# A change to a kernel

A Trainium2 kernel in raw Bass. Each change is traced through the code before it is run; then its result is given, and at the end why.

## The inputs

From the reference program:

~~~python
kernel_name = 'mk_seq_preln_d4_jaxref_r8_49b393'
~~~

The reference program's inputs, by name, type and shape:

~~~text
L0_attn_x: float32 [2, 512, 256]
L0_attn_Wq: float32 [256, 2048]
L0_attn_bq: float32 [2048]
L0_attn_Wk: float32 [256, 2048]
L0_attn_bk: float32 [2048]
L0_attn_Wv: float32 [256, 2048]
L0_attn_bv: float32 [2048]
L0_attn_Wo: float32 [2048, 256]
L0_attn_bo: float32 [256]
L0_ffn_router: float32 [256, 8]
L0_ffn_w_up_gate: float32 [8, 256, 352]
L0_ffn_w_down: float32 [8, 176, 256]
L0_ffn_shared_w_up_gate: float32 [256, 1408]
L0_ffn_shared_w_down: float32 [704, 256]
L1_attn_ln1_w: float32 [256]
L1_attn_ln1_b: float32 [256]
L1_attn_ln2_w: float32 [256]
L1_attn_ln2_b: float32 [256]
L1_attn_time_decay: float32 [256]
L1_attn_time_first: float32 [256]
L1_attn_tmk: float32 [256]
L1_attn_tmv: float32 [256]
L1_attn_tmr: float32 [256]
L1_attn_Wk: float32 [256, 256]
L1_attn_Wv: float32 [256, 256]
L1_attn_Wr: float32 [256, 256]
L1_attn_Wo: float32 [256, 256]
L1_attn_cmk: float32 [256]
L1_attn_cmr: float32 [256]
L1_attn_Wck: float32 [1024, 256]
L1_attn_Wcv: float32 [256, 1024]
L1_attn_Wcr: float32 [256, 256]
L1_ffn_wg: float32 [256, 8]
L1_ffn_fc1_w: float32 [8, 256, 1024]
L1_ffn_fc1_b: float32 [8, 1024]
L1_ffn_fc2_w: float32 [8, 1024, 256]
L1_ffn_fc2_b: float32 [8, 256]
L2_attn_norm_w: float32 [256]
L2_attn_in_proj_w: float32 [1024, 256]
L2_attn_conv_w: float32 [512, 1, 4]
L2_attn_conv_b: float32 [512]
L2_attn_x_proj_w: float32 [33, 512]
L2_attn_dt_w: float32 [512, 1]
L2_attn_dt_b: float32 [512]
L2_attn_A_log: float32 [512, 16]
L2_attn_D_param: float32 [512]
L2_attn_out_proj_w: float32 [256, 512]
L2_ffn_w_gate_up: float32 [2048, 256]
L2_ffn_w_proj: float32 [256, 1024]
L3_attn_wq: float32 [256, 256]
L3_attn_wk: float32 [256, 64]
L3_attn_wv: float32 [256, 64]
L3_attn_wo: float32 [256, 256]
L3_ffn_Wr: float32 [16, 256]
L3_ffn_bias: float32 [16]
L3_ffn_Wg: float32 [16, 256, 128]
L3_ffn_Wu: float32 [16, 256, 128]
L3_ffn_Wd: float32 [16, 128, 256]
L3_ffn_sWg: float32 [256, 128]
L3_ffn_sWu: float32 [256, 128]
L3_ffn_sWd: float32 [128, 256]
~~~

## The kernel

This version passes the check below. Parts that the changes do not touch are left out, as marked.

~~~python
from contextlib import ExitStack
import concourse.bass as bass
from concourse import mybir
import numpy as np
F32 = mybir.dt.float32
F32R = mybir.dt.float32r
BF16 = mybir.dt.bfloat16
U32 = mybir.dt.uint32
ALU = mybir.AluOpType
ACT = mybir.ActivationFunctionType
AX = mybir.AxisListType
P = 128
BATCH, SEQ, DM = 2, 512, 256
TOK = BATCH * SEQ
TT = TOK // P
KT = DM // P
ST = SEQ // P
# ... lines 18 to 30 left out
    def step(self, ins):
        ins.then_inc(self.sem, 1)
        self.n = self.n + 1
    def sync(self):
        self.eng.wait_ge(self.sem, self.n)
def build(nc, t, out):
    ctx = ExitStack()
    with ctx:
        def sb(name, shape, dt=F32):
            return fixed.take(name, shape, dt)
        def sem(name):
            return ctx.enter_context(nc.semaphore(name))
        psum = ctx.enter_context(nc.psum_tensor("psum", [P, 8, 512], F32))
        bank = [psum[:, i, :] for i in range(8)]
        class Region:
            def __init__(self, start, size):
                self.start, self.at, self.end = start, start, start + size
            def take(self, name, shape, dt=F32):
                here = self.at
                self.at += (int(np.prod(shape[1:])) * mybir.dt.size(dt) + 31) // 32 * 32
                assert self.at <= self.end, (name, self.at - self.start)
                return nc.alloc_sbuf_tensor_at(name, shape, dt, offset=here)
            def fresh(self):
                return Region(self.start, self.end - self.start)
# ... lines 55 to 57 left out
        w_odd = Region(w_even.end, 52 * 1024 + 128)
        work = Region(w_odd.end, nc.sbuf_usable_end - w_odd.end)
        def early(n, least):
            return isinstance(n, int) and n < least
        ident = sb("ident", [P, P])
# ... lines 63 to 72 left out
        before = sb("before", [P, P], BF16)
# ... lines 74 to 78 left out
        xnT = sb("xnT", [P, KT, TOK])
# ... lines 80 to 88 left out
        s_cols_mm = sem("columns_turned")
        s_cols = sem("columns_ready")
# ... lines 91 to 93 left out
        s_turn = sem("ln_feature_tile_turned")
        s_xT0 = sem("ln_feature_tile0_ready")
        s_xT1 = sem("ln_feature_tile1_ready")
        s_out = sem("output_stored")
# ... lines 98 to 123 left out
        s_exp = sem("a0_exp_done")
        s_inv = sem("a0_reciprocal_ready")
        s_prob = sem("a0_prob_ready")
        s_pT_mm = sem("a0_prob_turned")
        s_pT0, s_pT1 = sem("a0_probT_s0_ready"), sem("a0_probT_rest_ready")
        s_o_mm = sem("a0_pv_product")
# ... lines 130 to 136 stand in the diff
        TERMS = [(k, *parts) for k in range(KT) for parts in PARTS]
        routings = Count()
        routing_sems = [sem("router_loaded"), sem("router_product"), sem("logit_difference_ready"), sem("logit_exp_ready"),
                        sem("choice_ready"), sem("positions_product"), sem("weights_of_tokens_ready")]
        s_g_high, s_g_low = sem("gated_weights_high_ready"), sem("gated_weights_low_ready")
        s_xhi = sem("x_high_ready")
        s_xlo = sem("x_low_ready")
        s_hT_low = sem("gated_hiddenT_low_ready")
        def to_split(g):
            pieces = [(g.gu[:, k], g.gu_parts[0][:, k], g.gu_parts[1][:, k]) for k in range(KT)]
            for c, r in enumerate(g.rows):
                n = g.pairs + (g.single if c == 0 else 0)
                pieces.append((g.dn[0:r, 0:n, c], g.dn_parts[0][0:r, 0:n, c], g.dn_parts[1][0:r, 0:n, c]))
            return pieces
        gated_sems = [sem("gated_weights_loaded"), sem("gated_gate_up_product"), sem("gated_silu_ready"),
                      sem("gated_hidden_ready"), sem("gated_hidden_turned"), sem("gated_hiddenT_ready"),
                      sem("gated_half_product"), sem("gated_half_added")]
        def routing(g, w, wo_, ranks):
            name, routed, g.ranks = g.name, g.routed, ranks
            g.router = wo_.take(f"{name}_router", [P, KT, routed])
            g.logits = w.take(f"{name}_logits", [P, TT, routed])
            g.top = w.take(f"{name}_top", [P, TT, 8])
            g.top_at = w.take(f"{name}_top_at", [P, TT, 8], U32)
            g.top_f = w.take(f"{name}_top_f", [P, TT, 2])
            g.first = w.take(f"{name}_first", [P, TT, routed])
            g.second = w.take(f"{name}_second", [P, TT, routed])
            g.chosen = w.take(f"{name}_chosen", [P, 2, ranks * TT, routed], BF16)
            g.weight = w.take(f"{name}_weight", [P, TT, g.experts])
            g.tmp = [w.take(f"{name}_tmp{i}", [P, TT, routed]) for i in range(3)]
            g.small = [w.take(f"{name}_small{i}", [P, TT]) for i in range(5)]
            g.s_router, g.s_logits, g.s_diff, g.s_exp, g.s_chosen, g.s_count, g.s_weight = routing_sems
            g.turn = routings.next() + 1
        def gated(name, routed, shared, hidden, wo_, before_=None):
            g = Gated()
            g.name, g.routed, g.experts, g.hidden = name, routed, routed + shared, hidden
            g.pairs, g.single = g.experts // 2, g.experts % 2
            g.rows = [min(P, 2 * hidden - c) for c in range(0, 2 * hidden, P)]
            w = work.fresh()
            def parted(what, shape):
                at = wo_.at
                return (wo_.take(f"{name}_{what}", shape), w.take(f"{name}_{what}_high", shape, F32R),
                        nc.alloc_sbuf_tensor_at(f"{name}_{what}_low", shape, F32R, offset=at))
            g.gu, *g.gu_parts = parted("gate_up", [P, KT, g.experts, 2 * hidden])
            g.dn, *g.dn_parts = parted("down", [P, g.pairs + g.single, len(g.rows), DM])
            g.x_parts = [w.take(f"{name}_x_{c}", [P, KT, TOK], F32R) for c in ("high", "low")]
            routing(g, w, wo_, 1)
            g.silu = [w.take(f"{name}_silu{i}", [P, 2, hidden]) for i in range(2)]
            g.h = [w.take(f"{name}_h{i}", [P, len(g.rows) * P]) for i in range(2)]
            g.hT_parts = [[w.take(f"{name}_hT_{c}{i}", [P, len(g.rows) * P], F32R) for i in range(2)] for c in ("high", "low")]
            g.s_w, g.s_gu, g.s_silu, g.s_h, g.s_turn, g.s_hT, g.s_acc, g.s_res = gated_sems
            g.steps0 = 2 * (before_.pairs + before_.single) * ST if before_ else 0
            g.half0 = 2 if before_ else 0
            g.pieces0 = len(to_split(before_)) if before_ else 0
            g.loads = 27 if before_ else 12
            return g
        ffn0 = gated("f0", 8, 4, 176, w_odd.fresh())
# ... lines 193 to 244 left out
        s_w1 = sem("stage_weights_loaded")
        LOADED = {"m1": 16 * 7, "m2": 16 * 12, "a3": 16 * 16, "f3_router": 16 * 18}
# ... lines 247 to 269 left out
        ex.name, ex.routed, ex.experts = "f1", EXPERTS1, EXPERTS1
        w, wo_ = work.fresh(), w_odd.fresh()
# ... lines 272 to 290 left out
        share = w.take("f1_share", [P, 2, TT])
# ... lines 292 to 308 left out
        s_cleared = sem("f1_slot_rows_cleared_or_m2_c_rows_stored")
# ... lines 310 to 322 left out
        STATE, TAPS = 16, 4
# ... lines 324 to 475 left out
        for c, (tile_, b) in enumerate(((0, 0), (None, 0), (0, 1), (None, 1), (1, 0), (1, 1))):
            toks = slice(b * SEQ, (b + 1) * SEQ)
            if tile_ is None:
                QK3.append(((k_high3[:, toks], k_low3[:, toks]), 4 + c % 4, 1.0))
            else:
                QK3.append(((q_high3[:, tile_, toks], q_low3[:, tile_, toks]), 4 + c % 4, SCALE3))
# ... lines 482 to 491 stand in the diff
                for v in range(2):
                    step(v, v, 0)
                start = 1
            with eng.Fori(start, STATE * (half + 1) // 2) as i:
                for v in range(2):
                    step(2 * i + v, v, i)
        def walk(eng, g, step, end):
            for half in range(2):
                for j in range(ST):
                    step(half, 0, j)
                with eng.Fori(1, g.pairs) as q:
                    for j in range(ST):
                        step(half, q, j)
                if g.single:
# ... lines 506 to 511 left out
        def _(sp):
# ... lines 513 to 539 left out
            sp.dma_start(g.router[:], t["L0_ffn_router"].rearrange("(k p) e -> p k e", p=P)).then_inc(g.s_router, 16)
            for k in range(KT):
                sp.dma_start(g.gu[:, k, 0:8, :], t["L0_ffn_w_up_gate"].rearrange("e (k p) m -> k p e m", p=P)[k]).then_inc(g.s_w, 16)
# ... lines 543 to 578 left out
            sp.wait_ge(s_res, ADDED["m1"])
            sp.wait_ge(s_zeros, 1)
            sp.dma_start(slot_rows.rearrange("(p s) d -> p s d", p=P), taken[:, 0, 0:1, :].broadcast_to([P, 2 * TT, DM])
                         ).then_inc(s_cleared, 16)
            load_ternary(0)
            sp.dma_start(fc2_b[:], t["L1_ffn_fc2_b"].rearrange("(a e) d -> a e d", a=1).broadcast_to([P, EXPERTS1, DM])).then_inc(s_rows_b, 16)
# ... lines 585 to 591 left out
            for e in range(EXPERTS1):
# ... lines 593 to 604 left out
                elif e == 6:
                    sp.dma_start(in_raw[:], rows("L2_attn_in_proj_w")).then_inc(s_w1, 16)
                    sp.dma_start(out_raw[:], rows("L2_attn_out_proj_w")).then_inc(s_w1, 16)
                    sp.dma_start(xp_raw[:], t["L2_attn_x_proj_w"]).then_inc(s_w1, 16)
                    sp.dma_start(A_raw[:], rows("L2_attn_A_log")).then_inc(s_w1, 16)
                    sp.dma_start(conv_w[:], t["L2_attn_conv_w"].rearrange("(m p) a c -> p m (a c)", p=P)).then_inc(s_w1, 16)
            sp.wait_ge(s_bc, 1)
            sp.dma_start(c_rows, bc_f[STATE:2 * STATE, :]).then_inc(s_cleared, 16)
            sp.wait_ge(s_cleared, 32)
            for N in range(2 * STATE):
                if N >= 2:
                    sp.wait_ge(s_hc, 2 * N - 2)
                n = N % STATE
                sp.dma_start(c_wide[N % 2][:], c_rows[n:n + 1, :].broadcast_to([P, TOK])).then_inc(s_cw[N % 2], 16)
            sp.wait_ge(s_wt, len(turns1) + len(turns2) + len(turns6))
# ... lines 620 to 626 stand in the diff
                    for e in (0, 8):
                        loads3.append((g.gu[:, k, e:e + 8, c * P:(c + 1) * P], src[:, e:e + 8], g.s_w))
                    src = t["L3_ffn_" + shared].rearrange("(k p) m -> k p m", p=P)[k]
                    loads3.append((g.gu[:, k, 16, c * P:(c + 1) * P], src, g.s_w))
            for q in (0, 4):
                src = t["L3_ffn_Wd"].rearrange("(q c) p d -> p q c d", c=2)
                loads3.append((g.dn[:, q:q + 4, :, :], src[:, q:q + 4], g.s_w))
            loads3.append((g.dn[:, 8, 0, :], t["L3_ffn_sWd"], g.s_w))
            def stack(n):
                g, b, u = n // BATCH, n % BATCH, n % STACKS3
                toks = slice(b * SEQ, (b + 1) * SEQ)
                high, low = (part[32 * (g % 4):32 * (g % 4) + 32, g // 4, toks].bitcast(F32) for part in (q_high3, q_low3))
                for c, src in enumerate((high, low, high)):
                    sp.dma_start(q_stack3[u][32 * c:32 * c + 32, :].bitcast(F32), src).then_inc(s_stack3[u], 16)
                for c, part in enumerate((k_high3, k_high3, k_low3)):
# ... lines 642 to 646 left out
            for n in range(UNITS3):
# ... lines 648 to 652 left out
                    sp.wait_ge(s_low3, 6)
                if n >= STACKS3:
                    sp.wait_ge(s_scT3, NJ3 * (n + 1 - STACKS3))
                stack(n)
# ... lines 657 to 665 stand in the diff
            ch.step(pool.memset(ident[:], 0.0))
            ch.step(pool.memset(mask_bf[:], 0.0))
            ch.step(pool.memset(maskT_bf[:], 0.0))
            ch.sync()
            ch.step(pool.affine_select(ident[:], ident[:], pattern=[[-1, P]], base=0, channel_multiplier=1,
# ... lines 671 to 676 left out
            ch.step(pool.tensor_copy(ident_bf[:], ident[:]))
# ... lines 678 to 691 left out
            def put_tokens():
                pool.wait_ge(s_cleared, 16)
                pool.wait_ge(s_norm, TT * 6)
                pool.wait_ge(ex.s_weight, ex.turn)
# ... lines 696 to 724 left out
            def spread_and_states():
# ... lines 726 to 729 left out
                for c in range(3):
                    ins = pool.affine_select(select[:], select[:], pattern=[[-1, 2 * STATE], [0, P]], base=-2 * STATE * c,
# ... lines 732 to 735 left out
                ins.then_inc(s_const, 1)
# ... lines 737 to 747 left out
            def clear_stacks():
# ... lines 749 to 754 left out
                for c in range(2):
                    for u in range(STACKS3):
                        rows = k_stack3[u][96:128]
                        ins = pool.affine_select(rows, rows.bitcast(F32), pattern=[[-1, REP3], [0, SEQ]], base=-REP3 * c,
# ... lines 759 to 761 left out
                        else:
                            ins.then_inc(s_clear3, 1)
                    ch.sync()
                pool.wait_ge(s_clear3, STACKS3)
            def clear_v():
                pool.wait_ge(s_res, ADDED["f2"])
# ... lines 768 to 770 left out
            def low_parts(g):
                for n, (value, high, low) in enumerate(to_split(g)):
                    pool.wait_ge(s_g_high, g.pieces0 + n + 1)
                    pool.tensor_tensor(low, value, high.bitcast(F32), ALU.subtract).then_inc(s_g_low, 1)
            pool.wait_ge(s_const, 1)
            ln_rstd(0)
            for n in range(1, LNS):
# ... lines 778 to 785 stand in the diff
                if n == 7:
                    spread_and_states()
                if n == 8:
                    clear_stacks()
# ... lines 790 to 800 left out
        def _(pe):
            def ln_turn(n, src, m=None):
                for b in range(BATCH):
                    for k in range(KT):
# ... lines 805 to 809 left out
                        mm.then_inc(s_turn, 1)
            pe.wait_ge(s_const, 1)
            pe.wait_ge(s_rows, 16 * 5)
            pe.transpose(bank[7][:, 0:112], rows_a[:], ident[0:112, 0:112]).then_inc(s_cols_mm, 1)
# ... lines 814 to 904 left out
            def open_sums(c):
                pe.matmul(bank[c], ones_bf[0:1, :], zero_row[:], start=True, stop=True)
            def route(g, n, bias=None):
                pe.wait_ge(s_xT0, 2 * n + 2)
                pe.wait_ge(s_xT1, 2 * n + 2)
                pe.wait_ge(g.s_router, 16 * g.turn)
                for j in range(TT):
                    if bias is not None:
                        pe.matmul(bank[7][:, j * g.routed:(j + 1) * g.routed], ones_row[:], bias[:], start=True, stop=False)
                    for k in range(KT):
                        mm = pe.matmul(bank[7][:, j * g.routed:(j + 1) * g.routed], xnT[:, k, j * P:(j + 1) * P],
                                       g.router[:, k, :], start=(k == 0 and bias is None), stop=(k == KT - 1))
                mm.then_inc(g.s_logits, 1)
            def count_before(g):
                n = g.ranks * TT * g.routed
                pe.wait_ge(g.s_chosen, g.turn)
# ... lines 921 to 926 stand in the diff
                pe.wait_ge(s_g_low, g.pieces0 + KT)
                pe.wait_ge(s_xlo, 6 if g.half0 else 1)
                def at(half, q, j, back):
                    if j >= back:
# ... lines 931 to 934 left out
                def chunks(q):
                    return [(0, g.hidden)] if g.single and isinstance(q, int) and q == g.pairs else list(enumerate(g.rows))
                def gate_up(half, q, j, s):
                    pe.wait_ge(g.s_h, s - 1) if not (isinstance(s, int) and s < 2) else None
                    e_n = 1 if isinstance(q, int) and q == g.pairs else 2
                    for e in range(e_n):
                        for n, (k, x_, w_) in enumerate(TERMS):
# ... lines 942 to 946 left out
                def turn(half, q, j, s):
# ... lines 948 to 950 left out
                    mm.then_inc(g.s_turn, 1)
                def down(half, q, j, s):
                    pe.wait_ge(g.s_hT, s + 1)
                    pe.wait_ge(s_hT_low, s + 1)
# ... lines 955 to 965 left out
                def step(half, q, j):
                    stage(gate_up, half, q, j, 0)
                    stage(turn, half, q, j, 1)
                    stage(down, half, q, j, 2)
                for half in range(2):
                    if half:
                        pe.wait_ge(g.s_res, 2 * g.half0 + 2)
                    for c in (6, 7):
                        open_sums(c)
                    pe.wait_ge(s_g_low, g.pieces0 + len(to_split(g)))
# ... lines 976 to 1087 left out
            def state_space2():
# ... lines 1089 to 1124 left out
                def add_state(N, c):
                    pe.wait_ge(s_hc, 2 * N + c + 1)
                    for b in range(BATCH):
                        mm = pe.matmul(bank[2 * c + b], ident[:], hc2[c][:, b, :], start=False, stop=True,
                                       skip_group_check=True)
# ... lines 1130 to 1190 left out
            def attention3():
# ... lines 1192 to 1238 left out
                def turned_scores(n, i):
# ... lines 1240 to 1248 left out
                    for h, j in enumerate(heads):
                        pe.matmul(o[:, h], k_stack3[u][:, j, s0:s0 + P], q_stack3[u][:, s0:], start=(h == 0), stop=False,
                                  skip_group_check=True)
                    pe.matmul(o[:, :, 0:P], ident_bf[:], maskT_bf[:].unsqueeze(1).broadcast_to([P, len(heads), P]),
                              start=False, stop=True, skip_group_check=True).then_inc(s_scT3, 1)
                def attend(n, s):
# ... lines 1255 to 1261 left out
                    for j in range(REP3):
# ... lines 1263 to 1265 left out
                        mm = pe.matmul(bank[6][32 * j:32 * j + 32, s * P:], v_all3[:, b * ST + s, g, :],
                                       probT3[n % 2][:, at:at + wide], start=(s == 0), stop=(s == ST - 1), tile_position=(0, 32 * j),
                                       skip_group_check=True)
# ... lines 1269 to 1301 left out
                for b in range(BATCH):
                    for k in range(KT):
                        for j in range(ST):
                            mm = pe.transpose(bank[2 * b + k][:, j * P:(j + 1) * P], o3[:, b * ST + j, k * P:(k + 1) * P], ident[:])
# ... lines 1306 to 1308 left out
            def experts3():
                g = ffn3
                pe.wait_ge(s_res, ADDED["a3"])
                pe.wait_ge(s_w1, LOADED["f3_router"])
                for k in range(KT):
# ... lines 1314 to 1322 stand in the diff
            count_before(ffn0)
            gated_layer(ffn0)
            recurrence1()
            ln_turn(5, xn)
            route(ex, 2)
# ... lines 1328 to 1332 left out
            experts3()
        @block.scalar
        def _(act):
            def ln_copy(m):
                for b in range(BATCH):
                    act.wait_ge(s_turn, KT * BATCH * m + KT * b + 1)
                    act.copy(xnT[:, 0, b * SEQ:(b + 1) * SEQ], bank[2 * b][:]).then_inc(s_xT0, 1)
            ln_copy(0)
            with act.Fori(0, HEADS0 // 2) as i:
                for u in range(2):
                    for b in range(BATCH):
                        n = 4 * i + 2 * u + b
                        act.wait_ge(s_v_mm, n + 1)
                        act.copy(v0[:, b], bank[2][:].rearrange("p (j d) -> p j d", j=ST)).then_inc(s_v, 1)
                        for r, j in enumerate((3, 2, 0, 1)):
                            if j != 0:
                                act.wait_ge(s_nmax, 3 * n + min(r, 2) + 1)
                            act.activation(prob[:, T_AT[j]:T_AT[j] + (j + 1) * P],
                                           bank[3 + T_AT[j] // 512][:, T_AT[j] % 512:T_AT[j] % 512 + (j + 1) * P],
                                           ACT.Exp, bias=nmax[:, j:j + 1], accum_out=rsum[:, j:j + 1]).then_inc(s_exp, 1)
                        act.wait_ge(s_pT_mm, 3 * n + 1)
                        act.copy(probT[:, 0:512], bank[0][:]).then_inc(s_pT0, 1)
            def high_parts(g, m):
                act.wait_ge(g.s_w, 16 * g.loads)
                if g.half0:
                    act.wait_ge(s_oT3_mm, 4)
                else:
                    act.wait_ge(s_wo_mm, 4)
                for value, high, low in to_split(g):
                    act.copy(high, value).then_inc(s_g_high, 1)
                ln_copy(m)
                plain = 2 * (6 if g.half0 else 2)
                act.wait_ge(s_xT0, plain)
                act.wait_ge(s_xT1, plain)
                act.copy(g.x_parts[0][:], xnT[:]).then_inc(s_xhi, 1)
            def gated_layer(g):
                steps = (g.pairs + g.single) * ST
                def step(half, q, j):
                    s = g.steps0 + half * steps + q * ST + j
                    e_n = 1 if isinstance(q, int) and q == g.pairs else 2
                    act.wait_ge(g.s_gu, s + 1)
                    act.activation(g.silu[j % 2][:, 0:e_n, :], psum[:, 2 * (j % 2):2 * (j % 2) + e_n, 0:g.hidden],
                                   ACT.Silu).then_inc(g.s_silu, 1)
                    if not (isinstance(q, int) and q == 0 and j == 0):
                        turned(s - 1, (j + 1) % 2, g.pairs if isinstance(q, int) and q == g.pairs and j > 0 else None)
                def turned(s, odd, q=None):
                    n = P if q is not None and g.single else len(g.rows) * P
                    act.wait_ge(g.s_turn, s + 1)
                    act.copy(g.hT_parts[0][odd][:, 0:n], bank[4 + odd][:, 0:n]).then_inc(g.s_hT, 1)
                walk(act, g, step, lambda half: turned(g.steps0 + (half + 1) * steps - 1, 1, g.pairs))
# ... lines 1383 to 1393 left out
            def shifted(m, wname, bname):
                for b in range(BATCH):
                    act.wait_ge(s_turn, KT * BATCH * m + KT * b + 1)
                    act.activation(xp[:, 0, b, 1:], bank[2 * b], ACT.Identity, scale=col_b(wname, 0),
                                   bias=col_b(bname, 0)).then_inc(s_xp[0], 1)
# ... lines 1399 to 1425 left out
            def experts1():
# ... lines 1427 to 1432 left out
                def gelu(e):
                    if e >= 2:
                        act.wait_ge(s_eo_mm, e - 1)
                    for c in range(4):
                        act.wait_ge(s_fc1_mm, 4 * e + c + 1)
                        for m in range(2):
                            at = FC1B + MT * e + 2 * c + m
                            ins = act.activation(hid1[e % 2][:, 2 * c + m, :], bank[5 + c % 2][:, m * CAP1:(m + 1) * CAP1], ACT.Gelu,
                                                 bias=cols_a[:, at:at + 1])
# ... lines 1442 to 1447 left out
            def state_space2():
# ... lines 1449 to 1469 left out
                for half in range(2):
# ... lines 1471 to 1477 left out
                    for c in range(2):
                        act.wait_ge(s_z_mm, 2 * half + c + 1)
                        act.activation(sz2[:, c].rearrange("p (b s) -> p b s", b=BATCH), psum[:, 4 + 2 * c:6 + 2 * c, :],
                                       ACT.Silu).then_inc(s_sz, 1)
            def attention3():
# ... lines 1483 to 1494 left out
                for n in range(UNITS3 + 2):
                    if 2 <= n:
# ... lines 1497 to 1499 left out
                        act.copy(pvT3[:], bank[6]).then_inc(s_pvT3, 1)
# ... lines 1501 to 1503 left out
                for c in range(4):
                    act.wait_ge(s_oT3_mm, c + 1)
                    act.copy(o3T[:, c % 2, (c // 2) * SEQ:(c // 2 + 1) * SEQ], bank[c]).then_inc(s_oT3, 1)
            def ternary2():
                copy_turned(turns6)
                for b in range(BATCH):
                    for k in range(KT):
                        act.wait_ge(s_turn, KT * BATCH * 6 + KT * b + k + 1)
                        act.copy(x_hi[:, k, b * SEQ:(b + 1) * SEQ], bank[2 * b + k]).then_inc(s_xhi, 1)
                for n in range(BATCH * MT):
# ... lines 1514 to 1517 left out
                    act.activation(silu6[i][:], bank[4 + 2 * i], ACT.Silu).then_inc(s_silu6, 1)
# ... lines 1519 to 1522 left out
                    act.copy(h_hi[i][:], h6[i][:]).then_inc(s_hhi, 1)
                    act.activation(sq6[i][:], h6[i][:], ACT.Square).then_inc(s_sq6, 1)
            recurrence1()
            experts1()
# ... lines 1527 to 1536 stand in the diff
            def ln_stats(src, j):
                ch.step(dve.bn_stats(stats[:, j, :], src[:, j, :]))
            def layernorm(n, src, dst, done=None, first=1, per=1):
                for j in range(TT):
                    if done is not None and j % 2 == 0:
# ... lines 1542 to 1544 left out
            def normalise(n, src, dst):
# ... lines 1546 to 1551 left out
                for j in range(TT):
                    dve.tensor_scalar(dst[:, j, :], src[:, j, :], meanvar[:, j, 0:1], rstd[:, j:j + 1],
                                      ALU.subtract, ALU.mult).then_inc(s_norm, 1)
            def ln_copy(m):
                for b in range(BATCH):
                    dve.wait_ge(s_turn, KT * BATCH * m + KT * b + 2)
                    dve.tensor_copy(xnT[:, 1, b * SEQ:(b + 1) * SEQ], bank[2 * b + 1][:]).then_inc(s_xT1, 1)
            dve.wait_ge(s_x, 16)
            layernorm(0, x, xn)
            dve.wait_ge(s_cols_mm, 1)
            dve.tensor_copy(cols_a[:], bank[7][:, 0:112]).then_inc(s_cols, 1)
            ln_copy(0)
            dve.wait_ge(s_cols, 1)
# ... lines 1565 to 1572 left out
            def heads(i, last=False):
                for u in range(2):
                    for b in range(BATCH):
                        n = 4 * i + 2 * u + b
                        for r, j in enumerate((3, 2, 0, 1)):
# ... lines 1578 to 1580 left out
                            ins = dve.tensor_reduce(nmax[:, j:j + 1], o, AX.X, ALU.max, negate=True)
                            if j != 2:
                                ins.then_inc(s_nmax, 1)
                        if not (last and u == 1 and b == 1):
                            keys(2 * i + (2 * u + b + 1) // 2, n + 1, (b + 1) % 2)
                        dve.wait_ge(s_exp, 4 * n + 4)
                        dve.reciprocal(rinv[:], rsum[:]).then_inc(s_inv, 1)
                        dve.wait_ge(s_inv, n + 1)
                        for r, j in enumerate((3, 2, 0, 1)):
                            o = prob[:, T_AT[j]:T_AT[j] + (j + 1) * P]
                            ins = dve.tensor_scalar(o, o, rinv[:, j:j + 1], None, ALU.mult)
# ... lines 1592 to 1612 left out
            def add_residual(n):
                for c in range(4):
                    o = x[:, 2 * c:2 * c + 2, :]
                    dve.wait_ge(s_wo_mm, c + 1)
                    dve.tensor_tensor(o, o, bank[c][:].rearrange("p (j d) -> p j d", j=2), ALU.add).then_inc(s_res, 1)
            add_residual(0)
            def pick_two(g):
                for j in range(TT):
                    ch.step(dve.max(g.top[:, j, :], g.logits[:, j, :]))
                ch.sync()
                for j in range(TT):
                    ch.step(dve.max_index(g.top_at[:, j, :], g.top[:, j, :], g.logits[:, j, :]))
                ch.sync()
                ch.step(dve.tensor_copy(g.top_f[:], g.top_at[:, :, 0:2]))
                ch.sync()
                no = expert_no[:, 0:g.routed].unsqueeze(1).broadcast_to([P, TT, g.routed])
                for c, o in enumerate((g.first, g.second)):
                    ch.step(dve.tensor_tensor(o[:], no, g.top_f[:, :, c:c + 1].broadcast_to([P, TT, g.routed]), ALU.is_equal))
                ch.sync()
            def wide(small, g):
                return small[:].unsqueeze(2).broadcast_to([P, TT, g.routed])
            def choose(g, positions=True):
                dve.wait_ge(g.s_logits, g.turn)
# ... lines 1636 to 1638 left out
                dve.tensor_tensor(g.small[0][:], g.top[:, :, 1], g.top[:, :, 0], ALU.subtract).then_inc(g.s_diff, 1)
                if positions:
# ... lines 1641 to 1648 left out
                    for e in range(g.routed):
                        ins = dve.tensor_tensor_scan(g.chosen[:, 1, 1:, e], ones_bf[:, 0:n - 1], g.chosen[:, 0, 0:n - 1, e], 0.0,
                                                     ALU.mult, ALU.add)
                        if e < g.routed - 1:
# ... lines 1653 to 1658 stand in the diff
                ch.step(dve.reciprocal(g.small[3][:], g.small[2][:]))
                ch.sync()
                ch.step(dve.tensor_tensor(g.small[4][:], g.small[1][:], g.small[3][:], ALU.mult))
                ch.step(dve.tensor_tensor(g.tmp[0][:], g.first[:], wide(g.small[3], g), ALU.mult))
# ... lines 1663 to 1670 stand in the diff
            def clear(g):
                for i in range(2):
                    ch.step(dve.memset(g.h[i][:], 0.0))
                ch.step(dve.memset(g.weight[:, :, g.routed:], 1.0))
                ch.sync()
            g = ffn0
            layernorm(1, x, xn, s_res)
            ln_copy(1)
            low_x(g)
            choose(g)
            clear(g)
            dve.wait_ge(g.s_count, g.turn)
            dve.scalar_tensor_tensor(g.weight[:, :, 0:g.routed], bank[7][:, 0:TT * g.routed].rearrange("p (j e) -> p j e", j=TT),
                                     float(CAP0), g.tmp[2][:], ALU.is_lt, ALU.mult).then_inc(g.s_weight, 1)
            dve.wait_ge(g.s_weight, g.turn)
            def gated_layer(g):
                steps = (g.pairs + g.single) * ST
                def step(half, q, j):
                    s = g.steps0 + half * steps + q * ST + j
                    e_n = 1 if isinstance(q, int) and q == g.pairs else 2
                    dve.wait_ge(g.s_silu, s + 1)
                    for e in range(e_n):
                        ins = dve.scalar_tensor_tensor(
                            g.h[j % 2][:, e * g.hidden:(e + 1) * g.hidden], g.silu[j % 2][:, e, :],
                            g.weight[:, half * ST + j, bass.ds(2 * q + e, 1)],
                            bank[2 * (j % 2) + e][:, g.hidden:2 * g.hidden], ALU.mult, ALU.mult)
                    ins.then_inc(g.s_h, 1)
                    if not (isinstance(q, int) and q == 0 and j == 0):
                        low(s - 1, (j + 1) % 2, g.pairs if isinstance(q, int) and q == g.pairs and j > 0 else None)
                def low(s, odd, q=None):
                    n = P if q is not None and g.single else len(g.rows) * P
                    dve.wait_ge(g.s_hT, s + 1)
                    dve.tensor_tensor(g.hT_parts[1][odd][:, 0:n], bank[4 + odd][:, 0:n], g.hT_parts[0][odd][:, 0:n].bitcast(F32),
                                      ALU.subtract).then_inc(s_hT_low, 1)
                def end(half):
                    low(g.steps0 + (half + 1) * steps - 1, 1, g.pairs)
                    dve.wait_ge(g.s_acc, g.half0 + half + 1)
                    for c in range(2):
                        o = x[:, half * ST + 2 * c:half * ST + 2 * c + 2, :]
                        dve.tensor_tensor(o, o, bank[6 + c].rearrange("p (j d) -> p j d", j=2), ALU.add).then_inc(g.s_res, 1)
                walk(dve, g, step, end)
            gated_layer(ffn0)
            def shifted(m, wname, bname):
                for b in range(BATCH):
                    dve.wait_ge(s_turn, KT * BATCH * m + KT * b + 2)
# ... lines 1716 to 1798 left out
            def experts1():
# ... lines 1800 to 1866 left out
                for c in range(4):
                    dve.wait_ge(s_taken[c], 16 * 4)
                    for r in range(2):
                        for j in (2 * c, 2 * c + 1):
                            ins = dve.scalar_tensor_tensor(x[:, j, :], taken[:, r, j, :], share[:, r, j:j + 1], x[:, j, :], ALU.mult, ALU.add)
# ... lines 1872 to 1880 left out
            def state_space2():
# ... lines 1882 to 1911 left out
                for c in range(CT2):
# ... lines 1913 to 1915 left out
                    for j in range(1, TAPS):
                        ch.sync()
                        ins = dve.scalar_tensor_tensor(o, xi2[c % 2][:, :, j:j + SEQ], conv_w[:, c, j:j + 1], o, ALU.mult, ALU.add)
# ... lines 1919 to 1935 left out
                def state(N, v, i):
                    for c in range(2):
# ... lines 1938 to 1944 left out
                        for b in range(BATCH):
                            ins = dve.tensor_tensor_scan(h2[c][:, b], dec2[c][:, b], bank[4 + 2 * c + b], 0.0, ALU.mult, ALU.add)
# ... lines 1947 to 1985 left out
            def ternary2():
# ... lines 1987 to 2006 left out
                for j in range(TT):
                    ins = dve.scalar_tensor_tensor(x[:, j, :], bank[j // 2][:, (j % 2) * DM:(j % 2 + 1) * DM], inv6[:, j:j + 1],
# ... lines 2009 to 2012 left out
            def attention3():
# ... lines 2014 to 2033 left out
                def max_rows(n):
                    m, parts, pieces = max3[n % 2], max_parts3[n % 2], max_of3[n % 2]
# ... lines 2036 to 2042 left out
                    dve.tensor_tensor(parts[:, :, REP3:], m[:], parts[:, :, 0:REP3].bitcast(F32), ALU.subtract).then_inc(s_mparts3, 1)
# ... lines 2044 to 2067 left out
                for c in range(4):
                    o = x[:, 2 * c:2 * c + 2, :]
                    dve.wait_ge(s_wo3_mm, c + 1)
                    dve.tensor_tensor(o, o, bank[4 + c].rearrange("p (j d) -> p j d", j=2), ALU.add).then_inc(s_res, 1)
            def experts3():
                g = ffn3
# ... lines 2074 to 2086 stand in the diff
    'L0_attn_x', 'L0_attn_Wq', 'L0_attn_bq', 'L0_attn_Wk',
    'L0_attn_bk', 'L0_attn_Wv', 'L0_attn_bv', 'L0_attn_Wo',
    'L0_attn_bo', 'L0_ffn_router', 'L0_ffn_w_up_gate', 'L0_ffn_w_down',
    'L0_ffn_shared_w_up_gate', 'L0_ffn_shared_w_down', 'L1_attn_ln1_w', 'L1_attn_ln1_b',
# ... lines 2091 to 2099 left out
    'L3_attn_wo', 'L3_ffn_Wr', 'L3_ffn_bias', 'L3_ffn_Wg',
# ... lines 2101 to 2120 left out
~~~

## The check

Each version is built for the chip and then run in the instruction-level simulator with its race detector on. The run must end, and the outputs must be finite and agree with the reference within bounds. A version can fail by a data race, a semaphore race, a deadlock, NaN or inf, wrong values, a read of memory that it has not written, or a refusal by the build. The simulator fills memory that was never written with NaN and refuses most reads of bytes that still belong to an earlier tile.

## Change 1, to the kernel above

~~~diff
--- before.py
+++ after.py
@@ -130,7 +130,7 @@
         s_o = sem("a0_oT_ready")
         s_wo_mm = sem("a0_out_product")
         s_res = sem("residual_added")
-        ADDED = {"a0": 4, "m1": 8, "f1": 12, "m2": 16, "f2": 20, "a3": 24}
+        ADDED = {"a0": 4, "m1": 8, "f1": 12, "m2": 16, "f2": 20, "a3": 24, "f3": 28}
         class Gated:
             pass
         PARTS = ((0, 0), (1, 0), (0, 1))
@@ -482,10 +482,37 @@
         s_oT3_mm = sem("a3_out_turned")
         s_oT3 = sem("a3_outT_ready")
         s_wo3_mm = sem("a3_out_product")
-        ffn3 = gated("f3", 16, 1, 128, w_odd.fresh(), ffn0)
+        class Wide:
+            pass
+        TERMS_W = [(k, *parts) for k in range(KT) for parts in ((0, 0), (0, 1), (1, 0))]
+        s_wh, s_wl, s_wgu, s_wsilu, s_wh_mul, s_wdown = s_g_high, s_g_low, gated_sems[1], gated_sems[2], gated_sems[3], gated_sems[4]
+        WB = 3
+        s_wb = [gated_sems[5], gated_sems[6], s_hT_low]
+        ffn3 = Wide()
+        EXPERTS3, HID3 = 16, 128
+        w, wo_ = work.fresh(), w_odd.fresh()
+        ffn3.gu = wo_.take("f3_gate_up", [P, KT, EXPERTS3 + 1, 2 * HID3])
+        ffn3.dn = wo_.take("f3_down", [P, EXPERTS3 // 2 + 1, 2, DM])
+        ffn3.s_w, ffn3.loads = gated_sems[0], 12 + 15
+        ffn3.x = [w.take(f"f3_x_{c}", [P, KT, TOK], F32R) for c in ("high", "low")]
+        ffn3.w = [[w.take(f"f3_w_{c}{u}", [P, KT, 2 * HID3], F32R) for u in range(2)] for c in ("high", "low")]
+        ffn3.silu = [w.take(f"f3_silu{u}", [P, SEQ]) for u in range(2)]
+        ffn3.h = [w.take(f"f3_h{u}", [P, SEQ]) for u in range(2)]
+        ffn3.share = [w.take(f"f3_share{u}", [P, SEQ]) for u in range(WB)]
+        steps0 = 2 * (ffn0.pairs + ffn0.single) * ST
+        ffn3.high0 = len(to_split(ffn0))
+        ffn3.step0 = steps0
+        ffn3.share0 = [steps0, 2, steps0]
+        ffn3.steps = [(EXPERTS3, b, None) for b in range(BATCH)]
+        ffn3.steps += [(e, b, b * EXPERTS3 + e) for b in range(BATCH) for e in range(EXPERTS3)]
+        ffn3.name, ffn3.routed, ffn3.experts = "f3", EXPERTS3, EXPERTS3
+        routing(ffn3, w, w, 1)
+        logitsT = w.take("f3_logitsT", [EXPERTS3, TOK])
+        shareT = w.take("f3_shareT", [EXPERTS3, TOK])
+        share_rows = nc.dram_tensor("f3_share_rows", (EXPERTS3, TOK), F32, kind="Internal").ap()
         w = Region((work.end - 4096) // 32 * 32, 4096)
         wr_raw = w.take("f3_router_raw", [16, DM])
-        bias_row = w.take("f3_bias", [1, 16])
+        bias_col = w.take("f3_bias", [EXPERTS3, 1])
         def states(eng, half, step):
             start = STATE * half // 2
             if half == 0:
@@ -620,7 +647,7 @@
             for dst, name in ((wq3, "wq"), (wk3, "wk"), (wv3, "wv"), (wo3, "wo")):
                 sp.dma_start(dst[:], rows("L3_attn_" + name)).then_inc(s_w1, 16)
             g = ffn3
-            loads3 = [(wr_raw[:], t["L3_ffn_Wr"], s_w1), (bias_row[:], t["L3_ffn_bias"].rearrange("(a c) -> a c", a=1), s_w1)]
+            loads3 = [(wr_raw[:], t["L3_ffn_Wr"], s_w1), (bias_col[:], t["L3_ffn_bias"].rearrange("(a c) -> a c", c=1), s_w1)]
             for k in range(KT):
                 for c, (name, shared) in enumerate((("Wg", "sWg"), ("Wu", "sWu"))):
                     src = t["L3_ffn_" + name].rearrange("e (k p) m -> k p e m", p=P)[k]
@@ -657,9 +684,20 @@
                 if n >= 2:
                     for dst, src, loaded in loads3[2 * (n - 2):2 * (n - 1)]:
                         sp.dma_start(dst, src).then_inc(loaded, 16)
-            sp.wait_ge(ffn3.s_res, 8)
-            sp.dma_start(out.rearrange("b (j p) d -> p (b j) d", p=P), x[:]).then_inc(s_out, 16)
-            sp.wait_ge(s_out, 16)
+            sp.wait_ge(s_cols, 3 + BATCH)
+            sp.dma_start(share_rows, shareT[:]).then_inc(s_cleared, 16)
+            sp.wait_ge(s_cleared, 48)
+            g = ffn3
+            for s, (e, b, m) in enumerate(g.steps):
+                if m is not None:
+                    if m >= WB:
+                        sp.wait_ge(s_wh_mul, g.step0 + s - WB + 1)
+                    sp.dma_start(g.share[m % WB][:], share_rows[e:e + 1, b * SEQ:(b + 1) * SEQ].broadcast_to([P, SEQ])
+                                 ).then_inc(s_wb[m % WB], 16)
+            for c in range(4):
+                sp.wait_ge(s_res, ADDED["f3"] - 3 + c)
+                sp.dma_start(out.rearrange("b (j p) d -> p (b j) d", p=P)[:, 2 * c:2 * c + 2], x[:, 2 * c:2 * c + 2]).then_inc(s_out, 16)
+            sp.wait_ge(s_out, 64)
         @block.gpsimd
         def _(pool):
             ch = Chain(pool, s_pool)
@@ -778,8 +816,6 @@
                 ln_rstd(n)
                 if n == 1:
                     low_parts(ffn0)
-                if n == 10:
-                    low_parts(ffn3)
                 if n == 5:
                     put_tokens()
                     take_outputs()
@@ -921,6 +957,23 @@
                 pe.matmul(bank[7][:, 0:n], before[:], g.chosen[:, 0].rearrange("p j e -> p (j e)"), start=True, stop=False)
                 pe.matmul(bank[7][:, 0:n], ones_bf[:], g.chosen[:, 1].rearrange("p j e -> p (j e)"),
                           start=False, stop=True).then_inc(g.s_count, 1)
+            def wide_up(g, s):
+                e, b, _ = g.steps[s]
+                pe.wait_ge(s_wl, g.high0 + s + 1)
+                if s >= 2:
+                    pe.wait_ge(s_wh_mul, g.step0 + s - 1)
+                for c in range(2):
+                    for n, (k, w_, x_) in enumerate(TERMS_W):
+                        mm = pe.matmul(bank[4 + 2 * (s % 2) + c], g.w[w_][s % 2][:, k, c * P:(c + 1) * P],
+                                       g.x[x_][:, k, b * SEQ:(b + 1) * SEQ], start=(n == 0), stop=(n == len(TERMS_W) - 1))
+                mm.then_inc(s_wgu, 1)
+            def wide_down(g, s):
+                e, b, _ = g.steps[s]
+                pe.wait_ge(s_wh_mul, g.step0 + s + 1)
+                for j in range(ST):
+                    mm = pe.matmul(bank[2 * b + j // 2][:, (j % 2) * DM:(j % 2 + 1) * DM], g.h[s % 2][:, j * P:(j + 1) * P],
+                                   g.dn[:, e // 2, e % 2, :], start=False, stop=True, skip_group_check=True)
+                mm.then_inc(s_wdown, 1)
             def gated_layer(g):
                 steps = (g.pairs + g.single) * ST
                 pe.wait_ge(g.s_weight, g.turn)
@@ -1314,9 +1367,39 @@
                     mm = pe.transpose(bank[7][:, k * 16:(k + 1) * 16], wr_raw[:, k * P:(k + 1) * P], ident[0:16, 0:16])
                 mm.then_inc(s_cols_mm, 1)
                 ln_turn(10, xn)
-                route(g, 5, bias_row)
-                pe.wait_ge(g.s_w, 16 * (12 + 15))
-                gated_layer(g)
+                pe.wait_ge(s_xT0, 12)
+                pe.wait_ge(s_xT1, 12)
+                pe.wait_ge(g.s_router, 16 * g.turn)
+                for b in range(BATCH):
+                    for k in range(KT):
+                        mm = pe.matmul(bank[6 + b][0:EXPERTS3], g.router[:, k, :], xnT[:, k, b * SEQ:(b + 1) * SEQ],
+                                       start=(k == 0), stop=(k == KT - 1))
+                mm.then_inc(g.s_logits, 1)
+                pe.wait_ge(s_xhi, 9)
+                pe.wait_ge(s_xlo, 9)
+                wide_up(g, 0)
+                pe.wait_ge(s_cols, 2 + BATCH)
+                for j in range(TT):
+                    mm = pe.transpose(bank[3][:, j * EXPERTS3:(j + 1) * EXPERTS3], logitsT[:, j * P:(j + 1) * P],
+                                      ident[0:EXPERTS3, 0:EXPERTS3])
+                mm.then_inc(g.s_count, 1)
+                wide_up(g, 1)
+                for c in range(2):
+                    open_sums(c)
+                wide_down(g, 0)
+                wide_up(g, 2)
+                pe.wait_ge(g.s_weight, g.turn)
+                for j in range(TT):
+                    mm = pe.transpose(bank[2 + j // ST][0:EXPERTS3, (j % ST) * P:(j % ST + 1) * P], g.tmp[2][:, j, :], ident[:])
+                mm.then_inc(s_cols_mm, 1)
+                pe.wait_ge(s_cols, 3 + BATCH)
+                for c in range(2, 4):
+                    open_sums(c)
+                wide_down(g, 1)
+                for s in range(3, len(g.steps)):
+                    wide_up(g, s)
+                    wide_down(g, s - 1)
+                wide_down(g, len(g.steps) - 1)
             ln_turn(1, xn)
             pe.wait_ge(ffn0.s_w, 16 * 12)
             route(ffn0, 1)
@@ -1527,10 +1610,40 @@
             state_space2()
             ternary2()
             attention3()
-            high_parts(ffn3, 8)
-            act.wait_ge(ffn3.s_diff, ffn3.turn)
-            act.activation(ffn3.small[1][:], ffn3.small[0][:], ACT.Exp).then_inc(ffn3.s_exp, 1)
-            gated_layer(ffn3)
+            def wide_high(g, s):
+                if s >= 2:
+                    act.wait_ge(s_wgu, g.step0 + s - 1)
+                act.copy(g.w[0][s % 2][:], g.gu[:, :, g.steps[s][0], :]).then_inc(s_wh, 1)
+            def wide_silu(g, s):
+                act.wait_ge(s_wgu, g.step0 + s + 1)
+                if s >= 2:
+                    act.wait_ge(s_wh_mul, g.step0 + s - 1)
+                act.activation(g.silu[s % 2][:], bank[4 + 2 * (s % 2)], ACT.Silu).then_inc(s_wsilu, 1)
+            def experts3():
+                g = ffn3
+                act.wait_ge(s_res, ADDED["a3"])
+                act.wait_ge(g.s_w, 16 * g.loads)
+                wide_high(g, 0)
+                for b in range(BATCH):
+                    o = slice(b * SEQ, (b + 1) * SEQ)
+                    act.wait_ge(s_turn, KT * BATCH * 8 + KT * b + 1)
+                    act.copy(xnT[:, 0, o], bank[2 * b]).then_inc(s_xT0, 1)
+                    act.copy(g.x[0][:, 0, o], bank[2 * b]).then_inc(s_xhi, 1)
+                    act.wait_ge(s_xT1, 10 + b + 1)
+                    act.copy(g.x[0][:, 1, o], xnT[:, 1, o]).then_inc(s_xhi, 1)
+                wide_high(g, 1)
+                act.wait_ge(s_w1, LOADED["f3_router"])
+                act.wait_ge(g.s_logits, g.turn)
+                for b in range(BATCH):
+                    act.activation(logitsT[:, b * SEQ:(b + 1) * SEQ], bank[6 + b][0:EXPERTS3], ACT.Identity, bias=bias_col[:]).then_inc(s_cols, 1)
+                for s in range(len(g.steps)):
+                    wide_silu(g, s)
+                    if s + 2 < len(g.steps):
+                        wide_high(g, s + 2)
+                    if s == 0:
+                        act.wait_ge(g.s_diff, g.turn)
+                        act.activation(g.small[1][:], g.small[0][:], ACT.Exp).then_inc(g.s_exp, 1)
+            experts3()
         @block.vector
         def _(dve):
             ch = Chain(dve, s_vec)
@@ -1653,6 +1766,9 @@
                             ch.step(ins)
                     ch.sync()
                     ins.then_inc(g.s_chosen, 1)
+                shares(g)
+                ch.sync()
+            def shares(g):
                 dve.wait_ge(g.s_exp, g.turn)
                 ch.step(dve.tensor_scalar(g.small[2][:], g.small[1][:], 1.0, None, ALU.add))
                 ch.sync()
@@ -1663,8 +1779,26 @@
                 ch.sync()
                 ch.step(dve.tensor_tensor(g.tmp[1][:], g.second[:], wide(g.small[4], g), ALU.mult))
                 ch.sync()
-                ch.step(dve.tensor_tensor(g.tmp[2][:], g.tmp[0][:], g.tmp[1][:], ALU.add))
-                ch.sync()
+                ins = dve.tensor_tensor(g.tmp[2][:], g.tmp[0][:], g.tmp[1][:], ALU.add)
+                if g is ffn3:
+                    ins.then_inc(g.s_weight, 1)
+                else:
+                    ch.step(ins)
+            def wide_low(g, s):
+                dve.wait_ge(s_wh, g.high0 + s + 1)
+                dve.tensor_tensor(g.w[1][s % 2][:], g.gu[:, :, g.steps[s][0], :], g.w[0][s % 2][:].bitcast(F32), ALU.subtract).then_inc(s_wl, 1)
+            def wide_mul(g, s):
+                e, b, m = g.steps[s]
+                dve.wait_ge(s_wsilu, g.step0 + s + 1)
+                if s >= 2:
+                    dve.wait_ge(s_wdown, g.step0 + s - 1)
+                ins = dve.tensor_tensor(g.h[s % 2][:], g.silu[s % 2][:], bank[5 + 2 * (s % 2)], ALU.mult)
+                if m is not None:
+                    ch.step(ins)
+                    ch.sync()
+                    dve.wait_ge(s_wb[m % WB], g.share0[m % WB] + 16 * (m // WB) + 16)
+                    ins = dve.tensor_tensor(g.h[s % 2][:], g.h[s % 2][:], g.share[m % WB][:], ALU.mult)
+                ins.then_inc(s_wh_mul, 1)
             def low_x(g):
                 dve.wait_ge(s_xhi, 6 if g.half0 else 1)
                 dve.tensor_tensor(g.x_parts[1][:], xnT[:], g.x_parts[0][:].bitcast(F32), ALU.subtract).then_inc(s_xlo, 1)
@@ -2074,13 +2208,35 @@
                 dve.wait_ge(s_cols_mm, 4)
                 dve.tensor_copy(g.router[:], bank[7][:, 0:32].rearrange("p (k e) -> p k e", k=KT)).then_inc(g.s_router, 16)
                 layernorm(10, x, xn, s_res, ADDED["f2"] + 1)
-                ln_copy(8)
-                low_x(g)
-                choose(g, positions=False)
-                clear(g)
-                dve.tensor_copy(g.weight[:, :, 0:g.routed], g.tmp[2][:]).then_inc(g.s_weight, 1)
-                dve.wait_ge(g.s_weight, g.turn)
-                gated_layer(g)
+                wide_low(g, 0)
+                for b in range(BATCH):
+                    o = slice(b * SEQ, (b + 1) * SEQ)
+                    dve.wait_ge(s_turn, KT * BATCH * 8 + KT * b + 2)
+                    dve.tensor_copy(xnT[:, 1, o], bank[2 * b + 1]).then_inc(s_xT1, 1)
+                    dve.wait_ge(s_xT0, 10 + b + 1)
+                    dve.wait_ge(s_xT1, 10 + b + 1)
+                    for k in range(KT):
+                        dve.wait_ge(s_xhi, 4 + KT * b + k + 2)
+                        dve.tensor_tensor(g.x[1][:, k, o], xnT[:, k, o], g.x[0][:, k, o].bitcast(F32), ALU.subtract).then_inc(s_xlo, 1)
+                wide_low(g, 1)
+                dve.wait_ge(g.s_count, g.turn)
+                ch.step(dve.tensor_copy(g.logits[:], bank[3][:, 0:TT * g.routed].rearrange("p (j e) -> p j e", j=TT)))
+                ch.sync()
+                pick_two(g)
+                dve.tensor_tensor(g.small[0][:], g.top[:, :, 1], g.top[:, :, 0], ALU.subtract).then_inc(g.s_diff, 1)
+                wide_mul(g, 0)
+                wide_low(g, 2)
+                shares(g)
+                dve.wait_ge(s_cols_mm, 5)
+                dve.tensor_copy(shareT[:].rearrange("p (b s) -> p b s", b=BATCH), psum[0:EXPERTS3, 2:4, :]).then_inc(s_cols, 1)
+                for s in range(1, len(g.steps)):
+                    wide_mul(g, s)
+                    if s + 2 < len(g.steps):
+                        wide_low(g, s + 2)
+                for c in range(4):
+                    dve.wait_ge(s_wdown, g.step0 + len(g.steps) - (1 if c < 2 else 0))
+                    o = x[:, 2 * c:2 * c + 2, :]
+                    dve.tensor_tensor(o, o, bank[c].rearrange("p (j d) -> p j d", j=2), ALU.add).then_inc(s_res, 1)
             attention3()
             experts3()
 _INS = [
~~~

### Trace

1. The hunks in order.
 - `ADDED` gains "f3": 28.
 - The `gated("f3", ...)` set-up becomes a `Wide` object. It re-uses `s_g_high`, `s_g_low`, `gated_sems[1..6]` and `s_hT_low`, and adds buffers in `work`, `logitsT`, `shareT`, DRAM `share_rows` and `bias_col` [16,1].
 - SP: `bias_col` load, `share_rows` store, 32 broadcast loads into 3 slots, output in four pieces.
 - Pool: `low_parts(ffn3)` removed.
 - PE: `wide_up` (banks 4..7), `wide_down` (banks 0..3), logits in banks 6 and 7, turns in banks 3 and 2..3.
 - ACT: `wide_high`, `wide_silu`, new `experts3`.
 - DVE: `choose` split into `choose` and `shares`; `wide_low`, `wide_mul`, new `experts3`.

2. Space. `w_odd` holds 52*1024+128 = 53376 bytes. gate_up is 2*17*256*4 = 34816 and down is 9*2*256*4 = 18432, together 53248. It fits, and the router moves to `work`. New `work`: x 16384, weights 8192, silu 4096, h 4096, share 6144, routing about 4960, logitsT and shareT 8192, about 52 KB. The old layout put the high parts (53248) and x parts (16384) there, so it shrinks and stays clear of the last 4096 bytes.

3. Do the semaphore bases hold? ffn0 has 12 experts: pairs 6, single 0, ST 4, so `steps0` = 2*6*4 = 48. The gate-up, silu, h, turn and hT semaphores and `s_hT_low` end at 48, and `s_acc` at 2 by its waits `half0+half+1`. `share0` = [48, 2, 48] fits `s_wb`. `to_split(ffn0)` has 2+3 = 5 pieces (rows 128, 128, 96), so `high0` = 5. The old code waited for `s_xhi` and `s_xlo` 6 after one increment each, so both start at 5. Four new increments reach 9, as PE waits. DVE's `4 + KT*b + k + 2` gives 6, 7, 8, 9, in ACT's order. `s_xT0` and `s_xT1` go from 10 to 12.

4. `s_cols`: ACT adds two and PE waits for 4; DVE adds one and PE and SP wait for 5. This needs a base of 2. One increment is printed; another may lie in left-out lines, so the base cannot be confirmed. DVE's increment follows `s_cols_mm` 5, which PE issues after its wait for 4, so the two increment sources are ordered. `s_cleared` 16, 32, 48 is in order.

5. Do earlier `work` tenants still have accesses pending? ACT's first write follows `wait_ge(s_res, ADDED["a3"])`, after all four attention adds. DVE's first new write, the router copy, follows PE's wait on the same value. SP's share loads follow `s_cols` 5. All come after attention.

6. The weight load wait left PE. ACT keeps `wait_ge(g.s_w, 16 * g.loads)` with 27 loads: 12 old, 12 gate/up, 3 down. DVE's `wide_low` follows `s_wh`, PE's up follows `s_wl`, and PE's read of `g.dn` follows `s_wh_mul`. The chain covers each reader.

7. PSUM opening. ln_turn fills banks 0..3; ACT reads 0 and 2 twice, DVE reads 1 and 3. Logits enter banks 6 and 7 after `s_router` (bank 7's copy) and `s_res`. PE waits `s_xhi` 9 and `s_xT1` 12 before banks 0..3 are reused. ACT's logits reads of 6 and 7 end at `s_cols` 4, before `wide_up(1)` writes them. Bank 3's logits turn is copied by DVE and synced before `s_weight`, so the later share turn into 2 and 3 is ordered. `open_sums(2..3)` follows `s_cols` 5, after DVE's shareT copy. No bank is shared unordered.

8. Deadlock trial, first trips. PE `wide_up(0)` needs `s_wl` 6: ACT high(0), DVE low(0), no circle. `wide_up(1)` needs `s_wl` 7, and DVE issues low(1) before waiting `s_count`. `wide_down(0)` needs `s_wh_mul` 49: DVE `wide_mul(0)` follows pick_two and needs silu(0), from `s_wgu` 49. `wide_up(2)` needs `s_wl` 8: DVE low(2) waits for ACT high(2), which ACT issues before its `s_diff` wait. DVE `shares` needs Exp, which needs `s_diff`, incremented before `wide_mul(0)`. PE's `s_weight` wait then closes. Step 3's up needs low(3), which DVE issues after mul(1), and mul(1) needs silu(1), after Exp. No cycle.

9. Middle and last trips. s=5 is m=3, slot 0. SP waits `s_wh_mul` 48+5-3+1 = 51, step 2 finished, so slot 0 has been read and its load fully awaited. DVE waits 48+16+16 = 80. Two loads never overlap on one semaphore. At s=33, m=31, slot 1: 2+160+16 = 178, right for the 11th load of that slot. `wide_mul(33)` waits `s_wdown` 80, so down(31) has read `h[1]`.

10. Buffer reuse. `wide_high(s)` waits `s_wgu` of step s-2, which also implies DVE's low read. `wide_low(s)` follows it. `wide_silu(s)` and `wide_up(s)` wait `s_wh_mul` of s-2, covering ACT's read of the silu bank. The in-place share product comes after `ch.sync()`, meeting the Trainium skill's VectorE warning that same-engine read-after-write needs a semaphore. `shares` keeps its syncs, and `choose` still ends with one.

11. Is a DMA on a semaphore already at 48 or 2 a fault? The Trainium skill's DMA page advises a dedicated semaphore, 0 at first DMA use, with waits at multiples of 16. `s_wb` breaks that, and 2+16 is not a multiple. The counts are nevertheless exact, the earlier increments and their waits finish long before, and each wait needs its load's full 16. The harm would be a builder rule that is not printed; this remains a risk.

12. Operands. Logits [16,512] fill one bank, the `bias_col` scalar is [16,1] on matching partitions, and the turns use identity [16,16] or [128,128]. `wide_mul` has one PSUM input. Pool touches none.

13. Values. Gate is bank 4/6 and up is 5/7; e=16 maps to `dn[8,0]`, the shared slot, with weight 1. Share row e and columns b*512 match the token order. Bank 2b+j//2 is residual c. `open_sums` precedes every accumulation and the TERMS_W products mirror the old parts. Output pieces wait 25..28 and `s_out` reaches 64.

14. Weighing: the riskiest access is the three-slot share load, closed by `wait_ge(s_wh_mul, g.step0 + s - WB + 1)` and the matching `s_wb` wait. Residual doubts are the base of `s_cols` and the mixed-use semaphores. No printed line yields a failure; the forecast is a pass.

Verdict before the run: it passes the check (chance of passing: 77 in 100).

### Result

The version passed the check. It also gave the right result on a Trainium2 chip.

## Why change 1 passed

A near version failed with a data race:

~~~text
PsumBankConflict: PSUM bank conflict (core 0): Activation READ(psum) and the earlier DVE READ(psum) both use PSUM bank 1, partitions 0-31, and nothing orders them: the earlier instruction is DVE instruction #1772 and engine Activation is only synchronized with DVE instructions through #1766.
Prior Instruction I-10379 : DVE TensorCopy wait:S[ln_feature_tile_turned]>=34 out=[dt.float32@xnT_65_set+1024:[[2048, 128], [1, 512]]] in=[dt.float32@psum_set+512:[[4096, 128], [1, 512]]]  update:S[ln_feature_tile1_ready]++1
[cut]
~~~

From that version to this one:

~~~diff
--- before.py
+++ after.py
@@ -1627,9 +1627,9 @@
                 for b in range(BATCH):
                     o = slice(b * SEQ, (b + 1) * SEQ)
-                    for k in range(KT):
-                        act.wait_ge(s_turn, KT * BATCH * 8 + KT * b + k + 1)
-                        if k == 0:
-                            act.copy(xnT[:, 0, o], bank[2 * b]).then_inc(s_xT0, 1)
-                        act.copy(g.x[0][:, k, o], bank[2 * b + k]).then_inc(s_xhi, 1)
+                    act.wait_ge(s_turn, KT * BATCH * 8 + KT * b + 1)
+                    act.copy(xnT[:, 0, o], bank[2 * b]).then_inc(s_xT0, 1)
+                    act.copy(g.x[0][:, 0, o], bank[2 * b]).then_inc(s_xhi, 1)
+                    act.wait_ge(s_xT1, 10 + b + 1)
+                    act.copy(g.x[0][:, 1, o], xnT[:, 1, o]).then_inc(s_xhi, 1)
                 wide_high(g, 1)
                 act.wait_ge(s_w1, LOADED["f3_router"])
@@ -2212,10 +2212,11 @@
                 for b in range(BATCH):
                     o = slice(b * SEQ, (b + 1) * SEQ)
+                    dve.wait_ge(s_turn, KT * BATCH * 8 + KT * b + 2)
+                    dve.tensor_copy(xnT[:, 1, o], bank[2 * b + 1]).then_inc(s_xT1, 1)
+                    dve.wait_ge(s_xT0, 10 + b + 1)
+                    dve.wait_ge(s_xT1, 10 + b + 1)
                     for k in range(KT):
-                        if k == 0:
-                            dve.wait_ge(s_turn, KT * BATCH * 8 + KT * b + 2)
-                            dve.tensor_copy(xnT[:, 1, o], bank[2 * b + 1]).then_inc(s_xT1, 1)
                         dve.wait_ge(s_xhi, 4 + KT * b + k + 2)
-                        dve.tensor_tensor(g.x[1][:, k, o], bank[2 * b + k], g.x[0][:, k, o].bitcast(F32), ALU.subtract).then_inc(s_xlo, 1)
+                        dve.tensor_tensor(g.x[1][:, k, o], xnT[:, k, o], g.x[0][:, k, o].bitcast(F32), ALU.subtract).then_inc(s_xlo, 1)
                 wide_low(g, 1)
                 dve.wait_ge(g.s_count, g.turn)
~~~

The weakest place is the copy of the turned features out of banks 0 to 3, where ACT and DVE work together. The near version let ACT run `act.copy(g.x[0][:, k, o], bank[2 * b + k])` with k = 1, so for b = 0 ACT read bank 1. Its only wait was on `s_turn`, which DVE's copy of bank 1 also waits on. The message names that prior instruction: a DVE TensorCopy waiting for `ln_feature_tile_turned` >= 34 (32 + 2), reading psum+512, updating `ln_feature_tile1_ready`. The ACT line is cut from the message; in the diff the k = 1 copy is ACT's read of bank 1, and the repair removes it.

The deciding rule comes from the message and the Trainium skill's PSUM page: two engines in one bank and quadrant must be ordered, reads against reads included.

The passing version removes the sharing. ACT reads only bank `2 * b`, DVE only `2 * b + 1`. ACT takes the second half from SBUF, `act.copy(g.x[0][:, 1, o], xnT[:, 1, o])`, after `act.wait_ge(s_xT1, 10 + b + 1)`. DVE subtracts from `xnT` after waiting on `s_xT0` and `s_xT1`. In each pass over b, DVE copies its bank before it waits for ACT's copies of that pass, so no cycle forms. Later gate reads stay with ACT in banks 4 and 6, up reads with DVE in 5 and 7. The near version on a chip: not run.

The trace in hindsight. The forecast was right. Step 7 decided it: "ACT reads 0 and 2 twice, DVE reads 1 and 3" is the split that the near version lacked, though the step quotes only PE's `s_xT1` wait, not ACT's `s_xT1` wait or DVE's `s_xT0` wait, and step 8 does not trace the exchange between ACT and DVE there. Recounted: the new `work` of about 52 KB (52064 bytes), the `s_wb` waits 80 and 178, `s_xhi` 9, output waits 25 to 28, all hold. Step 14 ranked the share load riskiest; the near failure lay in the feature copy. Step 4's base of 2 for `s_cols` rested on left-out lines, and step 11's doubt about semaphores starting at 48 or 2 on an unseen builder rule; the pass, on the chip too, settles both for this kernel.

To carry over. When a change splits the evacuation of PSUM banks between ScalarE and VectorE, list which engine reads each bank and require an order, such as a wait, between any two engines on one bank and quadrant, even if both only read. Where one engine takes the other's half from SBUF instead, check the wait on that copy.
